# A change to a kernel

A Trainium2 kernel in raw Bass. Each change is traced through the code before it is run; then its result is given, and at the end why.

## The inputs

From the reference program:

~~~python
kernel_name = 'mk_cond_resid_d2_seqx_r8_f7ff6c'
~~~

The reference program's inputs, by name, type and shape:

~~~text
x: float32 [128, 32, 512]
itok_B_78_3631: int32 [128]
itok_B_2_6: int32 [128]
L0_cond_log_dt: float32 [32]
L0_cond_C: float32 [32, 64, 2]
L0_cond_log_A_real: float32 [32, 64]
L0_cond_A_imag: float32 [32, 64]
L0_cond_D: float32 [32]
L1_cond_W_gate: float32 [1376, 512]
L1_cond_W_up: float32 [1376, 512]
L1_cond_W_down: float32 [512, 1376]
L1_cond_A_gate: float32 [1, 16, 16, 512]
L1_cond_B_gate: float32 [1, 16, 1376, 16]
L1_cond_A_up: float32 [1, 16, 16, 512]
L1_cond_B_up: float32 [1, 16, 1376, 16]
L1_cond_A_down: float32 [1, 16, 16, 1376]
L1_cond_B_down: float32 [1, 16, 512, 16]
~~~

## The kernel

This version passes the check below. Parts that the changes do not touch are left out, as marked.

~~~python
from contextlib import ExitStack
import concourse.bass as bass
from concourse import mybir
F32 = mybir.dt.float32
F16 = mybir.dt.float16
I32 = mybir.dt.int32
ALU = mybir.AluOpType
ACT = mybir.ActivationFunctionType
P = 128
NB, NH, NL = 128, 32, 512
NST = 64
FF = 1376
R = 16
NAD = 16
KL = NL // P
FT = (FF + P - 1) // P
FLAST = FF - (FT - 1) * P
FH0 = 6 * P
FH1 = FF - FH0
FHS = [FH0, FH1]
CA, CC = 16, 32
KROW = NL + P
NW = 2 * KL * FF + FT * NL
WD0 = 2 * KL * FF
WCH = WD0 // NH
TB = 8
NT = NB // TB
TOK = TB * NH
Q = TOK // P
assert WD0 % NH == 0 and WCH <= NL
S_X, S_W, S_T, S_ACT, S_T2 = 8.0, 256.0, 4.0, 4.0, 2.0
G_SCALE = S_X * S_W
O_SCALE = S_ACT * S_W
assert S_T * S_W == 0.5 * G_SCALE and S_T2 * S_W == 0.5 * O_SCALE
TWO_PI = 6.283185307179586
TURN = 6.283185
LN2 = 0.6931471805599453
LN2_HI = 0.693145751953125
LN2_LO = LN2 - LN2_HI
MAGIC = 12582912.0
EXP_C = [1 / 5040, 1 / 720, 1 / 120, 1 / 24, 1 / 6, 0.5, 1.0, 1.0]
NLA = 2 * KL * R * NAD // 4
NLB = FF // 2
OFF_B = 4 * NLA
OFF_AD = OFF_B + 8 * NLB
NLD = 4 * FT * R
OFF_BD = OFF_AD + 4 * NLD
def build(nc, xt, wall, lora, par, dvec, length, adapter, out):
    ctx = ExitStack()
    with ctx:
        def sb(name, shape, dt):
            return ctx.enter_context(nc.sbuf_tensor(name, shape, dt))
        def sem(name):
            return ctx.enter_context(nc.semaphore(name))
        krev = nc.dram_tensor("krev", [NH, KROW], F32, kind="Internal").ap()
        a_scr = nc.dram_tensor("a_scr", [NAD, P, 2, 2 * KL * R], F16, kind="Internal").ap()
        b_scr = nc.dram_tensor("b_scr", [NAD, 3, R, 2, FF], F16, kind="Internal").ap()
        ad_scr = nc.dram_tensor("ad_scr", [NAD, P, 2, FT * R], F16, kind="Internal").ap()
        bd_scr = nc.dram_tensor("bd_scr", [NAD, 2, R, 2, NL], F16, kind="Internal").ap()
# ... lines 60 to 90 left out
        adapter_sb = sb("adapter_sb", [1, NB], I32)
        wf = [w_hi[:, :].bitcast(F32), w_lo[:, :].bitcast(F32)]
        NE = CA + CC + 1
        NX = NH * NE
        def tmp(i, n0, shape):
            n = 1
            for s in shape:
                n *= s
            v = wf[i][:, n0:n0 + n]
            if len(shape) == 2:
                v = v.rearrange("p (a b) -> p a b", a=shape[0])
            return v
# ... lines 103 to 117 left out
        lenf = wf[1][:, at1 + 64 + KL * NB + NB:at1 + 64 + KL * NB + 2 * NB]
        at1 += 64 + KL * NB + 2 * NB
        zrow = wf[1][0:NH, at1:at1 + P]
        onehot = wf[1][0:1, at1 + P:at1 + P + CA]
        dval = wf[1][0:1, at1 + P + CA:at1 + P + CA + NH]
        small0 = at1 + P + CA + NH
        s0 = [0]
        def col(n=NH):
            s0[0] += n
            assert small0 + s0[0] <= NW // 2
            return wf[1][:, small0 + s0[0] - n:small0 + s0[0]]
        params = col(5 * NH)
        ex_in = params[:, 0:2 * NH]
        a_im, c_re, c_im = [params[:, i * NH:(i + 1) * NH] for i in (2, 3, 4)]
        ex_k, ex_r, ex_p, ex_o = [col(2 * NH) for _ in range(4)]
        eg_k, eg_r, eg_p, eg_u, eg_o, t_im = [col() for _ in range(6)]
        a_re, d_re, d_im, e_re, e_im, w_re, w_im, den, ct_re, ct_im, u1, u2, coef_p, coef_q = \
            [col() for _ in range(14)]
        ps = ctx.enter_context(nc.psum_tensor("ps", [P, 8, 512], F32))
        s_par = sem("s_par")
        s_x = sem("s_x")
        s_pool = sem("s_pool")
        s_v = sem("s_v")
        s_a = sem("s_a")
        s_k = sem("s_k")
        s_kd = sem("s_kd")
        assert FT % 2 == 1
        HB = 4
        HT = 8
        B_AT = (2, 4)
        AD_AT = 6
        SPLIT_AT = {2: (0, 1), 3: (2,), 4: (3, 4), 5: (5,), 6: (6,), 7: (7, 8), 8: (9,), 9: (10,)}
        BD_AT = (2, 6)
        assert NH // HT * 2 == 8
        s_s = [sem(f"s_s{i}") for i in range(HB)]
        s_r = sem("s_r")
        s_w = [sem(f"s_w{i}") for i in range(HB)]
        s_y = sem("s_y")
        s_ym = sem("s_ym")
        s_x1 = sem("s_x1")
        s_wh = sem("s_wh")
        s_wl = sem("s_wl")
        s_ai = [sem(f"s_ai{i}") for i in range(4)]
        s_ah0 = sem("s_ah0")
        s_al0 = sem("s_al0")
        s_as = sem("s_as")
        s_bi = [sem(f"s_bi{i}") for i in range(2)]
        s_bh = sem("s_bh")
        s_bl = sem("s_bl")
        s_bs = [sem(f"s_bs{i}") for i in range(2)]
        s_adi = sem("s_adi")
# ... lines 169 to 202 left out
        def wait(eng, s, v):
            if not isinstance(v, int) or v > 0:
                eng.wait_ge(s, v)
        block = ctx.enter_context(nc.Block())
        NPAR = 4
        def parts(flat, n):
            return flat[:, 0:2 * n].bitcast(F32), flat[:, 2 * n:3 * n], flat[:, 3 * n:4 * n]
        def piece_a(i):
            return parts(up_lora[:, 2 * FF * i:2 * FF * (i + 1)], NLA)
        def piece_b(blk):
            return parts(up_lora[:, 2 * FF * blk:2 * FF * (blk + 1)], NLB)
        def piece_ad():
            return parts(ad_buf[:].rearrange("p b e k r -> p (b e k r)"), NLD)
        def piece_bd():
            return parts(down_lora[:, :], NL)
        V_STEP = {}
        V_KSB = [0]
        G_STEP = {"exp": 22, "mag": 23, "fac2": 24}
        def vector_part_a(dve, v):
            n = [0]
            def step(ins, name=None):
                n[0] += 1
                ins.then_inc(s_v, 1)
                dve.wait_ge(s_v, n[0])
                if name:
                    V_STEP[name] = n[0]
            def exp_poly(x, k, r, p, o):
                step(v.tensor_scalar(k, x, 1 / LN2, -125.0, ALU.mult, ALU.max))
                step(v.tensor_scalar(k, k, 126.0, MAGIC, ALU.min, ALU.add))
                step(v.tensor_scalar(k, k, MAGIC, None, ALU.subtract))
                step(v.scalar_tensor_tensor(r, k, -LN2_HI, x, ALU.mult, ALU.add))
                step(v.scalar_tensor_tensor(r, k, -LN2_LO, r, ALU.mult, ALU.add))
                step(v.tensor_scalar(p, r, EXP_C[0], None, ALU.mult))
                for c in EXP_C[1:-1]:
                    step(v.scalar_tensor_tensor(p, p, c, r, ALU.add, ALU.mult))
                step(v.tensor_scalar(o.bitcast(I32), k, 127.0, 8388608.0, ALU.add, ALU.mult))
                step(v.scalar_tensor_tensor(o, p, 1.0, o, ALU.add, ALU.mult))
            def bc(x, m):
                return x.unsqueeze(2).to_broadcast([x.shape[0], NH, m])
            dve.wait_ge(s_par, 16 * NPAR)
            exp_poly(ex_in, ex_k, ex_r, ex_p, ex_o)
            dt = ex_o[:, 0:NH]
            step(v.tensor_scalar(a_re, ex_o[:, NH:2 * NH], -1.0, None, ALU.mult))
            step(v.tensor_tensor(d_re, a_re, dt, ALU.mult), "d_re")
            step(v.tensor_tensor(d_im, a_im, dt, ALU.mult))
            step(v.tensor_scalar(t_im, d_im, 1 / TWO_PI, None, ALU.mult))
            dve.wait_ge(s_pool, 13)
            lagb = lags.unsqueeze(1).to_broadcast([P, NH, NE])
            step(v.tensor_tensor(theta, bc(t_im, NE), lagb, ALU.mult))
            step(v.tensor_scalar(turns, theta, MAGIC, None, ALU.add))
            step(v.scalar_tensor_tensor(theta, turns, MAGIC, theta, ALU.subtract, ALU.subtract), "theta")
            top, low = slice(0, NST), slice(NST, 2 * NST)
            step(v.scalar_tensor_tensor(abs_t[:, :, 0:CA + 1], theta[:, :, 0:CA + 1], -1.0, theta[:, :, 0:CA + 1],
                                        ALU.mult, ALU.max), "abs_1")
            step(v.scalar_tensor_tensor(abs_t[top, :, FAC2], theta[top, :, FAC2], -1.0, theta[top, :, FAC2],
                                        ALU.mult, ALU.max), "abs_2")
            step(v.tensor_tensor(u1, a_re, a_re, ALU.mult))
            step(v.tensor_tensor(u2, a_im, a_im, ALU.mult))
            step(v.tensor_tensor(u1, u1, u2, ALU.add))
            step(v.reciprocal(den, u1))
            dve.wait_ge(s_a, 2)
            dve.wait_ge(s_g, G_STEP["exp"])
            step(v.tensor_tensor(e_re, eg_o, cos_t[:, :, STEP], ALU.mult))
            step(v.tensor_tensor(e_im, eg_o, sin_t[:, :, STEP], ALU.mult))
            step(v.tensor_scalar(e_re, e_re, 1.0, None, ALU.subtract))
            step(v.tensor_tensor(u1, e_re, a_re, ALU.mult))
            step(v.tensor_tensor(u2, e_im, a_im, ALU.mult))
            step(v.tensor_tensor(u1, u1, u2, ALU.add))
            step(v.tensor_tensor(w_re, u1, den, ALU.mult))
            step(v.tensor_tensor(u1, e_im, a_re, ALU.mult))
            step(v.tensor_tensor(u2, e_re, a_im, ALU.mult))
            step(v.tensor_tensor(u1, u1, u2, ALU.subtract))
            step(v.tensor_tensor(w_im, u1, den, ALU.mult))
            step(v.tensor_tensor(u1, c_re, w_re, ALU.mult))
            step(v.tensor_tensor(u2, c_im, w_im, ALU.mult))
            step(v.tensor_tensor(ct_re, u1, u2, ALU.subtract))
            step(v.tensor_tensor(u1, c_re, w_im, ALU.mult))
            step(v.tensor_tensor(u2, c_im, w_re, ALU.mult))
            step(v.tensor_tensor(ct_im, u1, u2, ALU.add))
            step(v.tensor_scalar(coef_p[top], ct_re[top], 2.0, None, ALU.mult))
            step(v.tensor_scalar(coef_p[low], ct_im[low], -2.0, None, ALU.mult))
            step(v.tensor_scalar(coef_q[top], ct_im[top], -2.0, None, ALU.mult))
            step(v.tensor_scalar(coef_q[low], ct_re[low], -2.0, None, ALU.mult))
            step(v.tensor_tensor(g1, bc(coef_p, CA), cos_t[:, :, FAC1], ALU.mult))
            step(v.tensor_tensor(g2, bc(coef_q, CA), sin_t[:, :, FAC1], ALU.mult))
            step(v.tensor_tensor(g1, g1, g2, ALU.add))
            dve.wait_ge(s_a, 5)
            step(v.tensor_tensor(g1, g1, mag_t[:, :, FAC1], ALU.mult), "factors")
# ... lines 291 to 300 left out
        def _(dve):
            v = nc.vector
            vector_part_a(dve, v)
            def head(h, j):
                dve.wait_ge(s_y, h + 1)
                v.tensor_tensor(ym[:, j % 2, :], ps[:, j % 2, :], mask.rearrange("p k b -> p (k b)"),
                                ALU.mult).then_inc(s_ym, 1)
                dve.wait_ge(s_wh, h + 1)
                v.scalar_tensor_tensor(w_lo[:, bass.ds(h * WCH, WCH)], wring[:, j % HB, 0:WCH], S_W,
                                       w_hi[:, bass.ds(h * WCH, WCH)], ALU.mult, ALU.subtract).then_inc(s_wl, 1)
                xs = x1[:, :, bass.ds(h, 1), :].rearrange("p k a b -> p k (a b)")
                dve.wait_ge(s_ym, h + 1)
                v.tensor_tensor(xs, xs, ym[:, j % 2, :].rearrange("p (k b) -> p k b", k=KL),
                                ALU.add).then_inc(s_x1, 1)
            def piece_b_lo(g, blk):
                raw, hi, lo = piece_b(blk)
                dve.wait_ge(s_bh, g * 2 + blk + 1)
                v.scalar_tensor_tensor(lo, raw, S_W, hi, ALU.mult, ALU.subtract).then_inc(s_bl, 1)
            def piece_ad_lo(g):
                raw, hi, lo = piece_ad()
                dve.wait_ge(s_adh, g + 1)
                v.scalar_tensor_tensor(lo, raw, S_W, hi, ALU.mult, ALU.subtract).then_inc(s_adl, 1)
            dve.wait_ge(s_x, 16 * (NH // HB))
            with dve.Fori(0, NH // HT) as g:
                for j in range(HT):
                    head(g * HT + j, j)
                    if j in B_AT:
                        piece_b_lo(g, B_AT.index(j))
                    if j == AD_AT:
                        piece_ad_lo(g)
            dve.wait_ge(s_x1, NH)
            def stage_lo(t, par):
                dve.wait_ge(s_xh, t + 1)
                for k in range(KL):
                    v.scalar_tensor_tensor(xstage[:, par, 1, k].rearrange("p b h -> p h b"),
                                           x1[:, k, :, bass.ds(t * TB, TB)], S_X,
                                           xstage[:, par, 0, k].rearrange("p b h -> p h b"),
                                           ALU.mult, ALU.subtract).then_inc(s_xl, 1)
            def lora_pairs(t):
                dve.wait_ge(s_ta, t + 1)
                for b in range(4):
                    rows = slice(32 * b, 32 * b + 32)
                    v.tensor_scalar(sel[rows].rearrange("p (q g) r -> p q (g r)", q=Q),
                                    ps[rows, 7, 0:Q * P].rearrange("p (q n) -> p q n", q=Q)
                                    [:, :, 2 * R * b:2 * R * b + 2 * R],
                                    S_T / G_SCALE, None, ALU.mult).then_inc(s_sel, 1)
                dve.wait_ge(s_sel, (t + 1) * 4)
                v.tensor_copy(val[:, :, 0, :], sel[:]).then_inc(s_val, 1)
                v.tensor_copy(val[:, :, 2, :], sel[:]).then_inc(s_val, 1)
                dve.wait_ge(s_val, t * 3 + 2)
                v.scalar_tensor_tensor(val[:, :, 1, :], sel[:], 1.0, val[:, :, 0, :], ALU.mult,
                                       ALU.subtract).then_inc(s_val, 1)
                dve.wait_ge(s_val, t * 3 + 3)
                wait(dve, s_tp, t)
                for j in range(2):
                    v.tensor_scalar(tt[:, :, j, :], val[:].rearrange("p n e r -> p n (e r)"),
                                    pair_sel[:, j:j + 1], None, ALU.mult).then_inc(s_tt, 1)
            def lora_down(t):
                dve.wait_ge(s_d, (t + 1) * FT)
                wait(dve, s_t2p, t)
                for b in range(4):
                    rows = slice(32 * b, 32 * b + 32)
                    v.tensor_scalar(t2[rows, :, 2 * R * b:2 * R * b + R], ps[rows, 4:6, R * b:R * b + R],
                                    S_T2 / O_SCALE, None, ALU.mult).then_inc(s_t2h, 1)
                dve.wait_ge(s_t2h, (t + 1) * 4)
                for b in range(4):
                    rows = slice(32 * b, 32 * b + 32)
                    v.scalar_tensor_tensor(t2[rows, :, 2 * R * b + R:2 * R * (b + 1)],
                                           ps[rows, 4:6, R * b:R * b + R], S_T2 / O_SCALE,
                                           t2[rows, :, 2 * R * b:2 * R * b + R],
                                           ALU.mult, ALU.subtract).then_inc(s_t2, 1)
            def down_turned(t):
                dve.wait_ge(s_t2p, t + 1)
                wait(dve, s_acc, t)
                v.tensor_copy(t2a[:], ps[:, 6, 0:P].bitcast(F16).rearrange("p (q n) -> p q n", q=Q))\
                    .then_inc(s_t2a, 1)
            def evacuate(t):
                dve.wait_ge(s_acc, t + 1)
                wait(dve, s_out, t * 16)
                v.tensor_scalar(out_sb[:, 1, :], ps[:, 3, :], 1 / O_SCALE, None, ALU.mult).then_inc(s_ev1, 1)
            def block_act(t, par, m):
                n = t * FT + m
                turn = (par + m) % 2
                rows = slice(0, min(P, FF - m * P))
                dve.wait_ge(s_sg, n + 1)
                v.scalar_tensor_tensor(af[rows, turn], ps[rows, turn, TOK:2 * TOK], S_ACT / G_SCALE,
                                       sg[rows, turn], ALU.mult, ALU.mult).then_inc(s_af, 1)
                dve.wait_ge(s_ah, n + 1)
                v.tensor_tensor(act_hl[rows, m, 1], af[rows, turn], act_hl[rows, m, 0],
                                ALU.subtract).then_inc(s_al, 1)
            def piece_bd_lo(i):
                raw, hi, lo = piece_bd()
                dve.wait_ge(s_bdh, i + 1)
                v.scalar_tensor_tensor(lo, raw, S_W, hi, ALU.mult, ALU.subtract).then_inc(s_bdl, 1)
            def down_lo(m):
                dve.wait_ge(s_wh, NH + m + 1)
                v.scalar_tensor_tensor(w_lo[:, WD0 + m * NL:WD0 + (m + 1) * NL], wring[:, m % HB, :], S_W,
                                       w_hi[:, WD0 + m * NL:WD0 + (m + 1) * NL], ALU.mult,
                                       ALU.subtract).then_inc(s_wl, 1)
            def tile(t, par, first, last):
                for m in range(FT):
                    block_act(t, par, m)
                    if first and m in BD_AT:
                        piece_bd_lo(BD_AT.index(m))
                    for d in SPLIT_AT.get(m, ()) if first else ():
                        down_lo(d)
                    if m == 0 and not first:
                        lora_down(t - 1)
                    if m == 1 and not first:
                        down_turned(t - 1)
                    if m == 2 and not first:
                        evacuate(t - 1)
                    if m == 3 and not last:
# ... lines 414 to 427 left out
        def _(act):
            s = nc.scalar
            def piece_a_hi(i):
                raw, hi, _ = piece_a(i)
                act.wait_ge(s_ai[i], 16)
                s.activation(hi, raw, ACT.Copy, scale=S_W).then_inc(s_ah0, 1)
                act.wait_ge(s_ah0, 2 * i + 1)
                s.activation(raw, raw, ACT.Copy, scale=S_W).then_inc(s_ah0, 1)
            def piece_b_hi(g, blk, first):
                raw, hi, _ = piece_b(blk)
                act.wait_ge(s_bi[blk], 16 * (g + 1))
                if not first:
                    act.wait_ge(s_bs[blk], 16 * 3 * g)
                s.activation(hi, raw, ACT.Copy, scale=S_W).then_inc(s_bh, 1)
            def piece_ad_hi(g, first):
                raw, hi, _ = piece_ad()
                act.wait_ge(s_adi, 16 * (g + 1))
                if not first:
                    act.wait_ge(s_ads, 16 * 2 * g)
                s.activation(hi, raw, ACT.Copy, scale=S_W).then_inc(s_adh, 1)
# ... lines 448 to 460 left out
            for i in range(4):
                piece_a_hi(i)
            def head(g, j, first):
                h = g * HT + j
                act.wait_ge(s_s[j % HB], 16 * (2 * g + j // HB + 1))
                if not first:
                    act.wait_ge(s_y, h - 1)
                s.activation(toep[:, j % 2, :], s_ring[:, j % HB, ::-1], ACT.Copy).then_inc(s_r, 1)
                act.wait_ge(s_w[j % HB], 16 * (2 * g + j // HB + 1))
                s.activation(w_hi[:, bass.ds(h * WCH, WCH)], wring[:, j % HB, 0:WCH], ACT.Copy, scale=S_W)\
                    .then_inc(s_wh, 1)
            def heads(g, first):
                for j in range(HT):
                    head(g, j, first and j < 2)
                    if j in B_AT:
                        piece_b_hi(g, B_AT.index(j), first)
                    if j == AD_AT:
                        piece_ad_hi(g, first)
# ... lines 479 to 484 left out
            def stage_hi_first():
                for h0, h1 in ((0, NH - HT), (NH - HT, NH)):
                    act.wait_ge(s_x1, h1)
                    last = s.activation(xstage[:, 0, 0, :, :, h0:h1].rearrange("p k b h -> p k h b"),
                                        x1[:, :, h0:h1, 0:TB], ACT.Copy, scale=S_X)
                last.then_inc(s_xh, 1)
            def stage_hi(t, par):
                wait(act, s_acc, t - 1)
                s.activation(xstage[:, par, 0].rearrange("p k b h -> p k h b"),
                             x1[:, :, :, bass.ds(t * TB, TB)], ACT.Copy, scale=S_X).then_inc(s_xh, 1)
            def pairs_turned(t, par):
                act.wait_ge(s_tp, t + 1)
                wait(act, s_gu, (t - 1) * FT)
                s.activation(t_mov[0:3 * 2 * R, par].rearrange("p g q n -> p (g q n)"),
                             ps[0:3 * 2 * R, 6, 0:2 * P].bitcast(F16), ACT.Copy).then_inc(s_tm, 1)
            def evacuate(t):
                act.wait_ge(s_acc, t + 1)
                wait(act, s_out, t * 16)
                s.activation(out_sb[:, 0, :], ps[:, 2, :], ACT.Copy, scale=1 / O_SCALE).then_inc(s_ev0, 1)
            def block_act(t, par, m):
                n = t * FT + m
                turn = (par + m) % 2
                rows = slice(0, min(P, FF - m * P))
                act.wait_ge(s_gu, n + 1)
                wait(act, s_af, n - 1)
                s.activation(sg[rows, turn], ps[rows, turn, 0:TOK], ACT.Silu, scale=1 / G_SCALE).then_inc(s_sg, 1)
                act.wait_ge(s_af, n + 1)
                wait(act, s_d, n + 1 - FT)
                s.activation(act_hl[rows, m, 0], af[rows, turn], ACT.Copy).then_inc(s_ah, 1)
            def piece_bd_hi(i):
                raw, hi, _ = piece_bd()
                act.wait_ge(s_bdi, 16 * (i + 1))
                wait(act, s_bds, 16 * 4 * i)
                s.activation(hi, raw, ACT.Copy, scale=S_W).then_inc(s_bdh, 1)
            def down_hi(m):
                act.wait_ge(s_w[m % HB], 16 * (NH // HB + m // HB + 1))
                s.activation(w_hi[:, WD0 + m * NL:WD0 + (m + 1) * NL], wring[:, m % HB, :], ACT.Copy,
                             scale=S_W).then_inc(s_wh, 1)
            def tile(t, par, first, last):
                for m in range(FT):
                    block_act(t, par, m)
                    if first and m in BD_AT:
                        piece_bd_hi(BD_AT.index(m))
                    for d in SPLIT_AT.get(m, ()) if first else ():
                        down_hi(d)
                    if m == 2 and not first:
                        evacuate(t - 1)
                    if m == 3 and not last:
                        stage_hi(t + 1, 1 - par)
                    if m == 8 and not last:
                        pairs_turned(t + 1, 1 - par)
            stage_hi_first()
            pairs_turned(0, 0)
            tile(0, 0, True, False)
            with act.Fori(0, (NT - 2) // 2) as g:
                tile(g * 2 + 1, 1, False, False)
                tile(g * 2 + 2, 0, False, False)
            tile(NT - 1, 1, False, True)
            evacuate(NT - 1)
        @block.tensor
        def _(pe):
            mm = nc.tensor.matmul
            pe.wait_ge(s_v, V_STEP["factors"])
            pe.wait_ge(s_g, G_STEP["fac2"])
            for h in range(NH):
                c0 = CC * (h % 16)
                mm(ps[0:CA, 4 + h // 16, c0:c0 + CC], g1[:, h, :], fac2[:, h, :],
                   start=(h % 16 == 0), stop=False, skip_group_check=True)
            for i in range(2):
                last = mm(ps[0:CA, 4 + i, CC - 1::CC], onehot, dval[:, 16 * i:16 * i + 16],
                          start=False, stop=True, skip_group_check=True)
            last.then_inc(s_k, 1)
            def head(h, j, first):
                pe.wait_ge(s_r, h + 1)
                if not first:
                    pe.wait_ge(s_ym, h - 1)
                for lk in range(KL):
                    for mk in range(lk + 1):
                        last = mm(ps[:, j % 2, lk * P:(lk + 1) * P], toep[:, j % 2, (lk - mk) * P:(lk - mk + 1) * P],
                                  x1[:, mk, bass.ds(h, 1), :].rearrange("p a b -> p (a b)"),
                                  start=(mk == 0), stop=(mk == lk))
                last.then_inc(s_y, 1)
            pe.wait_ge(s_x, 16 * (NH // HB))
            for j in range(HB):
                head(j, j, j < 2)
            with pe.Fori(1, NH // HB) as g:
                for j in range(HB):
                    head(g * HB + j, j, False)
            def lora_a(t, par):
                if not (isinstance(t, int) and t == 0):
                    pe.wait_ge(s_xl, (t + 1) * KL)
                pe.wait_ge(s_ga, 16 * TB * (t + 1))
                wait(pe, s_tt, t * 2)
                if isinstance(t, int) and t == 0:
                    pe.wait_ge(s_wl, NH)
                for q in range(Q):
                    for k in range(KL):
                        if isinstance(t, int) and t == 0:
                            pe.wait_ge(s_xl, k + 1)
                        for xe, ae in ((0, 0), (0, 1), (1, 0)):
                            last = mm(ps[:, 7, q * P:(q + 1) * P],
                                      xstage[:, par, xe, k, 4 * q:4 * q + 4, :].rearrange("p b h -> p (b h)"),
                                      a_buf[:, 4 * q:4 * q + 4, ae, k, :],
                                      start=(k == 0 and xe == 0 and ae == 0), stop=(k == KL - 1 and xe == 1))
                last.then_inc(s_ta, 1)
            def turn_pairs(t):
                pe.wait_ge(s_tt, (t + 1) * 2)
                wait(pe, s_t2a, t - 1)
                for g in range(2):
                    for q in range(Q):
                        last = nc.tensor.transpose(ps[0:3 * 2 * R, 6, (g * Q + q) * 64:(g * Q + q) * 64 + 64].bitcast(F16),
                                                   tt[:, q * 2 + g].rearrange("p j n -> p (j n)"), ident[:])
                last.then_inc(s_tp, 1)
            def gate_up(t, par, m, between=None):
                n = t * FT + m
                turn = (par + m) % 2
                f = min(P, FF - m * P)
                wait(pe, s_af, n - 1)
                if m * P == 0:
                    pe.wait_ge(s_gb[0], 16 * TB * (t + 1))
                if m * P == FH0:
                    pe.wait_ge(s_gb[1], 16 * TB * (t + 1))
                half = 1 if m * P >= FH0 else 0
                fo = m * P - half * FH0
                for g in range(2):
                    o = ps[0:f, turn, g * TOK:(g + 1) * TOK]
                    for k in range(KL):
                        c0 = (g * KL + k) * FF + m * P
                        for we, xe in ((0, 0), (0, 1), (1, 0)):
                            w = (w_hi, w_lo)[we]
                            mm(o, w[:, c0:c0 + f], xstage[:, par, xe, k].rearrange("p b h -> p (b h)"),
                               start=(k == 0 and we == 0 and xe == 0), stop=False)
                    if m == 0 and g == 0:
                        if between is not None:
                            between()
                        pe.wait_ge(s_tm, t + 1)
                    for j in range(4):
                        last = mm(ps[0:f, turn, g * TOK + 64 * j:g * TOK + 64 * j + 64],
                                  b_half[half][0:3 * 2 * R, j, g, fo:fo + f],
                                  t_mov[0:3 * 2 * R, par, g, j // 2, 64 * (j % 2):64 * (j % 2) + 64],
                                  start=False, stop=(j == 3))
                last.then_inc(s_gu, 1)
            def down(t, m):
                kf = min(P, FF - m * P)
                pe.wait_ge(s_al, t * FT + m + 1)
                if isinstance(t, int) and t == 0:
                    pe.wait_ge(s_wl, NH + m + 1)
                if m == 0:
                    pe.wait_ge(s_gad, 16 * TB * (t + 1))
                    wait(pe, s_ev0, t)
                    wait(pe, s_ev1, t)
                    wait(pe, s_t2, t * 4)
                for q in range(Q):
                    w = slice(WD0 + m * NL, WD0 + (m + 1) * NL)
                    for ae, we in ((0, 0), (0, 1), (1, 0)):
                        a = act_hl[0:kf, m, ae, q * P:(q + 1) * P]
                        first = m == 0 and ae == 0 and we == 0
                        mm(ps[:, 2 + q, :], a, (w_hi, w_lo)[we][0:kf, w], start=first, stop=False)
                        last = mm(ps[:, 4 + q, 0:4 * R], a, ad_buf[0:kf, 4 * q:4 * q + 4, we, m, :],
                                  start=first, stop=(m == FT - 1 and ae == 1))
                last.then_inc(s_d, 1)
            def turn_down(t):
                pe.wait_ge(s_t2, (t + 1) * 4)
                wait(pe, s_tm, t + 1)
                for q in range(Q):
                    last = nc.tensor.transpose(ps[:, 6, q * 64:q * 64 + 64].bitcast(F16), t2[:, q, :], ident[:])
                last.then_inc(s_t2p, 1)
            def finish(t, par):
                pe.wait_ge(s_t2a, t + 1)
                pe.wait_ge(s_gbd, 16 * TB * (t + 1))
                for q in range(Q):
                    for e in range(2):
                        mm(ps[:, 2 + q, :], t2a[:, q, :], bd_buf[:, q, e, :], start=False, stop=False)
                    for k in range(KL):
                        for e in range(2):
                            last = mm(ps[:, 2 + q, k * P:(k + 1) * P], xstage[:, par, e, k, 4 * q:4 * q + 4, :].rearrange("p b h -> p (b h)"),
                                      ident_x[:], start=False, stop=(k == KL - 1 and e == 1))
                last.then_inc(s_acc, 1)
            def tile(t, par, first, last):
                for m in range(FT):
                    gate_up(t, par, m, (lambda: turn_pairs(0)) if first and m == 0 else None)
                    if not first:
                        if m == 0:
# ... lines 668 to 670 left out
                        if m == 2:
                            finish(t - 1, 1 - par)
                    if m == 6 and not last:
                        lora_a(t + 1, 1 - par)
                    if m == 8 and not last:
                        turn_pairs(t + 1)
                    for d in (DOWN_AT_0 if first else DOWN_AT).get(m, ()):
                        down(t, d)
            DOWN_AT_0 = {8: (0, 1, 2, 3, 4), 9: (5, 6, 7), 10: (8, 9)}
            DOWN_AT = {4: (0, 1, 2), 5: (3, 4), 6: (5,), 7: (6,), 8: (7,), 9: (8,), 10: (9,)}
            lora_a(0, 0)
            tile(0, 0, True, False)
            with pe.Fori(0, (NT - 2) // 2) as g:
                tile(g * 2 + 1, 1, False, False)
                tile(g * 2 + 2, 0, False, False)
            tile(NT - 1, 1, False, True)
            down(NT - 1, FT - 1)
            turn_down(NT - 1)
            finish(NT - 1, 1)
        @block.sync
        def _(sp):
            sp.dma_start(params, par).then_inc(s_par, 16)
            sp.dma_start(dval, dvec.unsqueeze(0)).then_inc(s_par, 16)
            sp.dma_start(leni, length.partition_broadcast(P)).then_inc(s_par, 16)
            sp.dma_start(adapter_sb[:], adapter).then_inc(s_par, 16)
            for i in range(4):
                sp.dma_start(piece_a(i)[0], lora[:, NLA * i:NLA * (i + 1)]).then_inc(s_ai[i], 16)
            for q in range(NH // HB):
                sp.dma_start(x1[:, :, q * HB:(q + 1) * HB, :],
                             xt[:, q].rearrange("p k (h b) -> p k h b", h=HB)).then_inc(s_x, 16)
            for i in range(4):
                sp.wait_ge(s_al0, i + 1)
                for e, src in enumerate(piece_a(i)[1:]):
                    sp.dma_start(a_scr[4 * i:4 * i + 4, :, e, :].rearrange("a p n -> p a n"),
                                 src.rearrange("p (a n) -> p a n", a=4)).then_inc(s_as, 16)
            def indices(t):
                return [sp.value_load(adapter_sb[:, bass.ds(t * TB + j, 1)], min_val=0, max_val=NAD - 1)
                        for j in range(TB)]
            def fetch_a(t, idx):
                wait(sp, s_ta, t)
                for j, a in enumerate(idx):
                    sp.dma_start(a_buf[:, j].rearrange("p e k n -> p e (k n)"),
                                 a_scr[bass.ds(a, 1)].squeeze(0)).then_inc(s_ga, 16)
            def strip_load(h, slot, first):
                if not first:
                    sp.wait_ge(s_r, h - HB + 1)
                sp.dma_start(s_ring[:, slot, :], strip(h)).then_inc(s_s[slot], 16)
            def weight_load(h, slot, first):
                if not first:
                    sp.wait_ge(s_wl, h - HB + 1)
                sp.dma_start(wring[:, slot, 0:WCH], wall[:, bass.ds(h * WCH, WCH)]).then_inc(s_w[slot], 16)
            def strip(h):
                return bass.AP(krev.tensor, h * KROW, [[1, P], [1, NL]])
            def load_b(g, blk, first):
                src = lora[:, bass.ds(g * NLB + OFF_B + 4 * NLB * blk, NLB)]
                if not first:
                    sp.wait_ge(s_bl, g * 2 + blk - 1)
                sp.dma_start(piece_b(blk)[0], src).then_inc(s_bi[blk], 16)
            def store_b(g, blk):
                _, hi, lo = piece_b(blk)
                col = g * NLB
                sp.wait_ge(s_bl, g * 2 + blk + 1)
                for e, src in ((2, lo), (1, hi), (0, hi)):
                    dst = bass.AP(b_scr.tensor, col + (24 * blk + e) * R * 2 * FF,
                                  [[3 * R * 2 * FF, 8], [2 * FF, R], [1, NLB]])
                    sp.dma_start(dst, src).then_inc(s_bs[blk], 16)
            def load_ad(g, first):
                src = lora[:, bass.ds(g * NLD + OFF_AD, NLD)]
                if not first:
                    sp.wait_ge(s_adl, g)
                sp.dma_start(piece_ad()[0], src).then_inc(s_adi, 16)
            def store_ad(g):
                _, hi, lo = piece_ad()
                row = g * (4 * P * 2 * FT * R)
                sp.wait_ge(s_adl, g + 1)
                for e, src in ((1, lo), (0, hi)):
                    dst = bass.AP(ad_scr.tensor, row + e * FT * R, [[2 * FT * R, P], [P * 2 * FT * R, 4], [1, FT * R]])
                    sp.dma_start(dst, src.rearrange("p (a n) -> p a n", a=4)).then_inc(s_ads, 16)
            def heads(g, first):
                for j in range(HT):
                    strip_load(g * HT + j, j % HB, first and j < HB)
                    if not first or j >= HB:
                        weight_load(g * HT + j, j % HB, False)
                    if first and j == HB - 1:
                        fetch_a(0, adapters)
                    if not first:
                        if j in (0, 2):
                            store_b(g - 1, j // 2)
                        if j in (1, 3):
                            load_b(g, j // 2, False)
                        if j == 4:
                            store_ad(g - 1)
                    if j == 5:
                        load_ad(g, first)
            for h in range(HB):
                weight_load(h, h, True)
            sp.wait_ge(s_pool, 1)
            sp.dma_start(krev[:, NL:KROW], zrow).then_inc(s_kd, 16)
            adapters = indices(0)
            sp.wait_ge(s_v, V_KSB[0])
            sp.wait_ge(s_a, 6)
            sp.dma_start(krev[:, 0:NL].rearrange("h (a c) -> a h c", a=CA), ksb[0:CA]).then_inc(s_kd, 16)
            sp.wait_ge(s_as, 16 * 8)
            for blk in range(2):
                load_b(0, blk, True)
            sp.wait_ge(s_kd, 32)
            heads(0, True)
            with sp.Fori(1, NH // HT) as g:
                heads(g, False)
            for blk in range(2):
                store_b(NH // HT - 1, blk)
            for blk in range(2):
                sp.wait_ge(s_bs[blk], 16 * 3 * 4)
            def fetch_b(t, idx, half, prev):
                if prev:
                    sp.wait_ge(s_gu, (t - 1) * FT + (FH0 // P if half == 0 else FT))
                f0 = FH0 * half
                for j, a in enumerate(idx):
                    r0 = 3 * R * (j % 2)
                    sp.dma_start(b_half[half][r0:r0 + 3 * R, j // 2],
                                 b_scr[bass.ds(a, 1), :, :, :, f0:f0 + FHS[half]]
                                 .rearrange("a e r g f -> (a e r) g f")).then_inc(s_gb[half], 16)
            def fetch_ad(t, idx, prev):
                if prev:
                    sp.wait_ge(s_d, t * FT)
                else:
                    sp.wait_ge(s_ads, 16 * 2 * 4)
                for j, a in enumerate(idx):
                    sp.dma_start(ad_buf[:, j].rearrange("p e k n -> p e (k n)"),
                                 ad_scr[bass.ds(a, 1)].squeeze(0)).then_inc(s_gad, 16)
            def fetch_bd(t, idx, prev):
                if prev:
                    sp.wait_ge(s_acc, t)
                else:
                    sp.wait_ge(s_bds, 16 * 4 * 2)
                for j, a in enumerate(idx):
                    r0 = 2 * R * (j % 4)
                    sp.dma_start(bd_buf[r0:r0 + 2 * R, j // 4],
                                 bd_scr[bass.ds(a, 1)].rearrange("a e r g f -> (a e r) g f")).then_inc(s_gbd, 16)
            def load_down(m):
                sp.wait_ge(s_wl, NH + m + 1 - HB)
                sp.dma_start(wring[:, m % HB, :], wall[:, WD0 + m * NL:WD0 + (m + 1) * NL])\
                    .then_inc(s_w[m % HB], 16)
            def store(t):
                sp.wait_ge(s_ev0, t + 1)
                sp.wait_ge(s_ev1, t + 1)
                sp.dma_start(out[bass.ds(t * TOK, TOK), :].rearrange("(q p) n -> p q n", q=Q), out_sb[:])\
                    .then_inc(s_out, 16)
            fetch_b(0, adapters, 0, False)
            store_ad(NH // HT - 1)
            for m in range(HB):
                load_down(m)
            fetch_b(0, adapters, 1, False)
            second = indices(1)
            fetch_a(1, second)
            for m in range(HB, 7):
                load_down(m)
            fetch_ad(0, adapters, False)
            for m in range(7, FT):
                load_down(m)
            fetch_b(1, second, 0, True)
            fetch_bd(0, adapters, False)
            fetch_b(1, second, 1, True)
            fetch_ad(1, second, True)
            fetch_bd(1, second, True)
            with sp.Fori(2, NT) as t:
                idx = indices(t)
                store(t - 2)
                fetch_a(t, idx)
                fetch_b(t, idx, 0, True)
                fetch_b(t, idx, 1, True)
                fetch_ad(t, idx, True)
                fetch_bd(t, idx, True)
            store(NT - 2)
            store(NT - 1)
            sp.wait_ge(s_out, 16 * NT)
        @block.gpsimd
        def _(pool):
            g = nc.gpsimd
            g.memset(zrow, 0.0).then_inc(s_pool, 1)
            g.iota(lags[:, 0:CA], [[-CC, CA]], base=CC * (CA - 1), channel_multiplier=0,
                   allow_small_or_imprecise_dtypes=True).then_inc(s_pool, 1)
            g.iota(lags[:, FAC2], [[-1, CC]], base=CC - 1, channel_multiplier=0,
                   allow_small_or_imprecise_dtypes=True).then_inc(s_pool, 1)
            g.memset(lags[:, STEP:STEP + 1], 1.0).then_inc(s_pool, 1)
            g.iota(ioti.rearrange("p (k b) -> p k b", k=KL), [[P, KL], [0, NB]], base=0, channel_multiplier=1,
                   allow_small_or_imprecise_dtypes=True).then_inc(s_pool, 1)
            g.memset(onehot, 0.0).then_inc(s_pool, 1)
            g.memset(ident[:], 0.0).then_inc(s_pool, 1)
# ... lines 860 to 864 left out
            for m, v in ((ident, 1.0), (ident_x, O_SCALE / S_X)):
                g.affine_select(out=m[:], in_=m[:], compare_op=ALU.not_equal, fill=v, base=0,
                                pattern=[[-1, P]], channel_multiplier=1).then_inc(s_pool, 1)
            g.memset(half_pi[:], TWO_PI / 4).then_inc(s_pool, 1)
            steps = [0]
            def step(ins):
                steps[0] += 1
                ins.then_inc(s_g, 1)
                pool.wait_ge(s_g, steps[0])
# ... lines 874 to 891 left out
            for i in range(4):
                raw, hi, lo = piece_a(i)
                pool.wait_ge(s_ah0, 2 * (i + 1))
                g.tensor_tensor(lo, raw, hi, ALU.subtract).then_inc(s_al0, 1)
            pool.wait_ge(s_y, NH)
            for i in range(2):
# ... lines 898 to 901 left out
                for d in range(2):
                    for e, src in enumerate((hi, lo)):
                        pool.dma_start(bd_scr[8 * i:8 * i + 8, d, :, e, :], src).then_inc(s_bds, 16)
def kernel(x, itok_B_78_3631, itok_B_2_6, L0_cond_log_dt, L0_cond_C, L0_cond_log_A_real, L0_cond_A_imag, L0_cond_D,
           L1_cond_W_gate, L1_cond_W_up, L1_cond_W_down, L1_cond_A_gate, L1_cond_B_gate, L1_cond_A_up,
# ... lines 907 to 910 left out
    def arr(a):
        return np.asarray(a)
    xt = arr(x).transpose(2, 1, 0).reshape(KL, P, NH // 4, 4 * NB).transpose(1, 2, 0, 3)
# ... lines 914 to 932 left out
    par = np.tile(np.concatenate(par, axis=1), (2, 1))
# ... lines 934 to 940 left out
    for name, a in ins.items():
        a = np.ascontiguousarray(a)
        arrays[name] = a
        aps[name] = nc.dram_tensor(name, a.shape, mybir.dt.from_np(a.dtype), kind="ExternalInput").ap()
    y = nc.dram_tensor("y", (NB * NH, NL), F32, kind="ExternalOutput").ap()
# ... lines 946 to 949 left out
~~~

## The check

Each version is built for the chip and then run in the instruction-level simulator with its race detector on. The run must end, and the outputs must be finite and agree with the reference within bounds. A version can fail by a data race, a semaphore race, a deadlock, NaN or inf, wrong values, a read of memory that it has not written, or a refusal by the build. The simulator fills memory that was never written with NaN and refuses most reads of bytes that still belong to an earlier tile.

## Change 1, to the kernel above

~~~diff
--- before.py
+++ after.py
@@ -33,6 +33,8 @@
 O_SCALE = S_ACT * S_W
 assert S_T * S_W == 0.5 * G_SCALE and S_T2 * S_W == 0.5 * O_SCALE
 TWO_PI = 6.283185307179586
+PI_HI = 6.28125
+PI_LO = TWO_PI - PI_HI
 TURN = 6.283185
 LN2 = 0.6931471805599453
 LN2_HI = 0.693145751953125
@@ -136,6 +138,7 @@
         ps = ctx.enter_context(nc.psum_tensor("ps", [P, 8, 512], F32))
         s_par = sem("s_par")
         s_x = sem("s_x")
+        s_x2 = sem("s_x2")
         s_pool = sem("s_pool")
         s_v = sem("s_v")
         s_a = sem("s_a")
@@ -144,6 +147,9 @@
         assert FT % 2 == 1
         HB = 4
         HT = 8
+        X_EARLY = 6
+        X_TURN = X_EARLY * HB // HT
+        assert X_TURN * HT == X_EARLY * HB and NH // HT == X_TURN + 1
         B_AT = (2, 4)
         AD_AT = 6
         SPLIT_AT = {2: (0, 1), 3: (2,), 4: (3, 4), 5: (5,), 6: (6,), 7: (7, 8), 8: (9,), 9: (10,)}
@@ -245,7 +251,11 @@
             step(v.tensor_scalar(a_re, ex_o[:, NH:2 * NH], -1.0, None, ALU.mult))
             step(v.tensor_tensor(d_re, a_re, dt, ALU.mult), "d_re")
             step(v.tensor_tensor(d_im, a_im, dt, ALU.mult))
-            step(v.tensor_scalar(t_im, d_im, 1 / TWO_PI, None, ALU.mult))
+            step(v.tensor_scalar(u1, d_im, 1 / TWO_PI, MAGIC, ALU.mult, ALU.add))
+            step(v.tensor_scalar(u1, u1, MAGIC, None, ALU.subtract))
+            step(v.scalar_tensor_tensor(u2, u1, -PI_HI, d_im, ALU.mult, ALU.add))
+            step(v.scalar_tensor_tensor(u2, u1, -PI_LO, u2, ALU.mult, ALU.add))
+            step(v.tensor_scalar(t_im, u2, 1 / TWO_PI, None, ALU.mult))
             dve.wait_ge(s_pool, 13)
             lagb = lags.unsqueeze(1).to_broadcast([P, NH, NE])
             step(v.tensor_tensor(theta, bc(t_im, NE), lagb, ALU.mult))
@@ -320,14 +330,18 @@
                 raw, hi, lo = piece_ad()
                 dve.wait_ge(s_adh, g + 1)
                 v.scalar_tensor_tensor(lo, raw, S_W, hi, ALU.mult, ALU.subtract).then_inc(s_adl, 1)
-            dve.wait_ge(s_x, 16 * (NH // HB))
-            with dve.Fori(0, NH // HT) as g:
+            def heads(g):
                 for j in range(HT):
                     head(g * HT + j, j)
                     if j in B_AT:
                         piece_b_lo(g, B_AT.index(j))
                     if j == AD_AT:
                         piece_ad_lo(g)
+            dve.wait_ge(s_x, 16 * X_EARLY)
+            with dve.Fori(0, X_TURN) as g:
+                heads(g)
+            dve.wait_ge(s_x2, 16 * (NH // HB - X_EARLY))
+            heads(X_TURN)
             dve.wait_ge(s_x1, NH)
             def stage_lo(t, par):
                 dve.wait_ge(s_xh, t + 1)
@@ -564,10 +578,14 @@
                                   x1[:, mk, bass.ds(h, 1), :].rearrange("p a b -> p (a b)"),
                                   start=(mk == 0), stop=(mk == lk))
                 last.then_inc(s_y, 1)
-            pe.wait_ge(s_x, 16 * (NH // HB))
+            pe.wait_ge(s_x, 16 * X_EARLY)
             for j in range(HB):
                 head(j, j, j < 2)
-            with pe.Fori(1, NH // HB) as g:
+            with pe.Fori(1, X_EARLY) as g:
+                for j in range(HB):
+                    head(g * HB + j, j, False)
+            pe.wait_ge(s_x2, 16 * (NH // HB - X_EARLY))
+            with pe.Fori(X_EARLY, NH // HB) as g:
                 for j in range(HB):
                     head(g * HB + j, j, False)
             def lora_a(t, par):
@@ -695,14 +713,11 @@
             sp.dma_start(adapter_sb[:], adapter).then_inc(s_par, 16)
             for i in range(4):
                 sp.dma_start(piece_a(i)[0], lora[:, NLA * i:NLA * (i + 1)]).then_inc(s_ai[i], 16)
-            for q in range(NH // HB):
+            def x_load(q, s):
                 sp.dma_start(x1[:, :, q * HB:(q + 1) * HB, :],
-                             xt[:, q].rearrange("p k (h b) -> p k h b", h=HB)).then_inc(s_x, 16)
-            for i in range(4):
-                sp.wait_ge(s_al0, i + 1)
-                for e, src in enumerate(piece_a(i)[1:]):
-                    sp.dma_start(a_scr[4 * i:4 * i + 4, :, e, :].rearrange("a p n -> p a n"),
-                                 src.rearrange("p (a n) -> p a n", a=4)).then_inc(s_as, 16)
+                             xt[:, q].rearrange("p k (h b) -> p k h b", h=HB)).then_inc(s, 16)
+            for q in range(X_EARLY):
+                x_load(q, s_x)
             def indices(t):
                 return [sp.value_load(adapter_sb[:, bass.ds(t * TB + j, 1)], min_val=0, max_val=NAD - 1)
                         for j in range(TB)]
@@ -746,13 +761,24 @@
                 for e, src in ((1, lo), (0, hi)):
                     dst = bass.AP(ad_scr.tensor, row + e * FT * R, [[2 * FT * R, P], [P * 2 * FT * R, 4], [1, FT * R]])
                     sp.dma_start(dst, src.rearrange("p (a n) -> p a n", a=4)).then_inc(s_ads, 16)
+            def store_a():
+                for i in range(4):
+                    sp.wait_ge(s_al0, i + 1)
+                    for e, src in enumerate(piece_a(i)[1:]):
+                        sp.dma_start(a_scr[4 * i:4 * i + 4, :, e, :].rearrange("a p n -> p a n"),
+                                     src.rearrange("p (a n) -> p a n", a=4)).then_inc(s_as, 16)
+                sp.wait_ge(s_as, 16 * 8)
+                for blk in range(2):
+                    load_b(0, blk, True)
             def heads(g, first):
                 for j in range(HT):
                     strip_load(g * HT + j, j % HB, first and j < HB)
                     if not first or j >= HB:
                         weight_load(g * HT + j, j % HB, False)
                     if first and j == HB - 1:
-                        fetch_a(0, adapters)
+                        for q in range(X_EARLY, NH // HB):
+                            x_load(q, s_x2)
+                        store_a()
                     if not first:
                         if j in (0, 2):
                             store_b(g - 1, j // 2)
@@ -766,15 +792,14 @@
                 weight_load(h, h, True)
             sp.wait_ge(s_pool, 1)
             sp.dma_start(krev[:, NL:KROW], zrow).then_inc(s_kd, 16)
+            sp.wait_ge(s_par, 16 * NPAR)
             adapters = indices(0)
             sp.wait_ge(s_v, V_KSB[0])
             sp.wait_ge(s_a, 6)
             sp.dma_start(krev[:, 0:NL].rearrange("h (a c) -> a h c", a=CA), ksb[0:CA]).then_inc(s_kd, 16)
-            sp.wait_ge(s_as, 16 * 8)
-            for blk in range(2):
-                load_b(0, blk, True)
             sp.wait_ge(s_kd, 32)
             heads(0, True)
+            fetch_a(0, adapters)
             with sp.Fori(1, NH // HT) as g:
                 heads(g, False)
             for blk in range(2):
~~~

### Trace

1. Hunks in order.
- Constants `PI_HI`, `PI_LO`.
- A new semaphore `s_x2`.
- `X_EARLY = 6`, `X_TURN = 6*4//8 = 3`, and an assert.
- Vector setup: one instruction for `t_im` becomes five, through `u1`, `u2`.
- Vector heads: a loop of 3 turns, then a wait on `s_x2`, then turn 3 unrolled.
- PE heads: split at group 6 with a wait on `s_x2`.
- SP: six `x1` loads on `s_x`. The `a_scr` stores leave the start.
- SP: `store_a` collects those stores, the `s_as` wait and the first two `load_b`. It is called at j == 3 of turn 0, after two late `x1` loads on `s_x2`.
- SP: a new wait on `s_par` before `indices(0)`. `fetch_a(0, adapters)` moves behind `heads(0, True)`.

2. Assert values: NH=32, HB=4, HT=8. `X_TURN * HT` = 24 = `X_EARLY * HB`, and `NH // HT` = 4 = 3+1. Both hold.

3. Are the new operands of the range reduction legal and initialised? `u1` and `u2` come from `col()`, NH columns on all partitions, as `d_im` does. `u1` is written first from `d_im`, and `u2` is written from `u1` and `d_im`. Every `step` increments `s_v` and waits for that count, so each in-place use is ordered on the Vector engine, where the Trainium skill says a same-engine read after write needs the semaphore. The later use `step(v.tensor_tensor(u1, a_re, a_re, ALU.mult))` rewrites both columns, so nothing expects older contents.

4. Is the value still right? `u1` becomes the nearest integer to d_im/2π: adding 12582912 in fp32 rounds to an integer and the next step subtracts it. `u2 = d_im - 6.28125*u1 - PI_LO*u1`, with 6.28125 = 201/32, so the high product is exact for moderate u1. `t_im` thus differs from the old one by a whole number of turns. It is multiplied by `lags`: multiples of 32 up to 480, 31 down to 0, and 1. All are integers, so the product moves by whole turns, which `theta = round - theta` removes. The smaller argument has less rounding error. The magnitude side names `d_re`, which is untouched. Values stay right.

5. Do the four extra steps shift counts awaited elsewhere? Printed consumers use `V_STEP["factors"]` and `V_KSB[0]`, computed from the counter while the vector block is traced, before the PE and SP blocks. `s_a` and `s_g` counts are not altered. Some waits on `s_v` in the omitted parts are unseen; the named entries "d_re", "theta", "abs_1" are there for them.

6. Vector heads. First trip g=0: h=0..7, all in x1 groups q=0,1. Last looped trip g=2: h=16..23, groups 4,5. `dve.wait_ge(s_x, 16 * X_EARLY)` is 96, equal to all increments ever made on `s_x`, so no partial completion can satisfy it. Then `s_x2` >= 32 equals two loads of 16. `heads(3)` gives h=24..31 as Python ints. `bass.ds(h, 1)` with an int is already used by the PE for `head(j, j, j < 2)`, and the remaining arguments are plain integers. `s_bh` waits are 3*2+blk+1 = 7, 8, and `s_adh` is 4, as before. Total `s_x1` is 24+8 = 32, matching `wait_ge(s_x1, NH)`.

7. PE heads. Group 0 is static, groups 1..5 cover h=4..23, groups 6..7 cover h=24..31. j and `j % 2` remain aligned, since every group has four heads, so banks 0 and 1 alternate as before. `pe.wait_ge(s_ym, h - 1)` at h=24 wants 23, produced by vector head 22 before it needs `s_x2`. No cycle there.

8. Do the late `x1` loads collide with running heads? They write head columns 24..31; heads 0..23 read and write columns 0..23. Scalar reads of `x1` begin in `stage_hi_first` behind `s_x1` of 24, for h 0..23, and 32 for the rest. The vector updates of 24..31 follow its own wait on `s_x2`. No printed reader still waits for 128 on `s_x`.

9. SP order and deadlock. SP issues strips 0..3 at j=0..3 with no wait, since `first and j < HB`. The weight loads 0..3 were issued earlier. At j=3 it issues the two x loads and waits for `s_al0` 1..4. Pool produces those after `s_ah0` 2,4,6,8, and Scalar runs `piece_a_hi` 0..3 before its heads. Neither needs a head. Scalar then runs heads 0,1,2 and stops in `piece_b_hi(0, 0)` at `s_bi[0]` >= 16, which `load_b(0, 0, True)` supplies after `s_as`; SP is not waiting on it. At j=4 SP waits for `s_r` >= 1 and `s_wl` >= 1: Scalar head 0 and Vector head 0, fed by `s_x` of 96. It closes.

10. Bytes of `up_lora`: `load_b(0, blk, True)` overwrites pieces a. Before it stand `s_al0` 1..4 (Pool reads finished, and transitively Scalar's in-place writes) and `s_as` >= 128, eight stores of 16. The full count means all stores finished.

11. `fetch_a(0, adapters)` reads `a_scr`. It is now after `heads(0, True)`, which contains the `s_as` wait of 128 on the same SP. Its eight increments reach 128 on `s_ga`, the PE's need at t=0. The next `fetch_a(1, second)` waits for `s_ta` 1. Ordered.

12. Removed waits. The old SP start waited for `s_al0` before everything else. What leaned on it? `adapter_sb`: `indices(0)` now has `sp.wait_ge(s_par, 16 * NPAR)`, four DMAs, 64, so the value load is covered directly. `wring` loads 0..3 may now land during the setup; printed setup temporaries lie in `wf`, the views of `w_hi` and `w_lo`, not in `wring`. The declaration lines are omitted and not guessed at.

13. Heads can now start before Pool finishes the `lo` pieces. Does a head overwrite Pool temporaries in `w_hi`/`w_lo`? Head 0 needs a strip, which needs `s_kd` of 32, hence `ksb`, hence `s_k`, hence the PE's wait on `G_STEP["fac2"]` = 24. Printed Pool work after that touches only `up_lora`. Whether an omitted Pool step comes after 24 cannot be told. DMA reads of `zrow` and `ksb` are completed by `s_kd` 32.

14. `load_ad(0, True)` at j=5 and the turns 1..3 of `store_b`, `load_b` and `store_ad` keep their waits and their order. `s_bs` ends at 16*3*4 per block.

15. Weighing: no fault is found. The riskiest new access is the late `x1` load beside running heads, closed by `dve.wait_ge(s_x2, 16 * (NH // HB - X_EARLY))` and the same wait on the PE. Next is the early start of heads beside Pool's piece work: the chain from `s_kd` to `fac2` as printed covers Pool's temporaries in `w_hi`/`w_lo`, and the piece work touches `up_lora`. The forecast is that the version passes; the residual risk lies in omitted aliases.

Verdict before the run: it passes the check (chance of passing: 84 in 100).

### Result

The version passed the check.

## Why change 1 passed

A near version failed with a data race:

~~~text
RaceCondition: Single-core race (core 0)
READ(adapter_sb) without proper synchronization with prior op WRITE(adapter_sb) that updates s_par to 64, but this READ only waited on s_par >= 0. The prior op is SDMA packets on HWDGE queue of SP (qSPDynamicHW) engines 0 (#3 on engine 0).
Prior Instruction I-4377 :  SP DMACopy out=[dt.int32@adapter_sb_set:[[128, 1], [1, 128]]] in=[dt.int32@adapter_set:[[128, 1], [1, 128]]] queue=qSPDynamicHW mode=Copy oob_is_err=True cce_op=AluOpType.bypass single_packet=False ant_dge_precooked=True  update:S[s_par]+=16
Current Instruction I-4395 :  SP TensorLoad out=[R[SP_tmp_load_adapter_sb_4394]] in=[dt.int32@adapter_sb_set:[[128, 1], [1, 1]]] 
~~~

From that version to this one:

~~~diff
--- before.py
+++ after.py
@@ -793,4 +793,5 @@
             sp.wait_ge(s_pool, 1)
             sp.dma_start(krev[:, NL:KROW], zrow).then_inc(s_kd, 16)
+            sp.wait_ge(s_par, 16 * NPAR)
             adapters = indices(0)
             sp.wait_ge(s_v, V_KSB[0])
~~~

The easiest place to break was the read of `adapter_sb` by `adapters = indices(0)`. `sp.dma_start(adapter_sb[:], adapter)` is the last of four loads on `s_par`, taking it to 64.

The old SP program waited for `s_al0` before `indices(0)`. Pool raises `s_al0` after its setup steps. These likely follow Vector's `dve.wait_ge(s_par, 16 * NPAR)`, but the Pool lines are left out. The change moves those waits into `store_a`, behind `indices(0)`. The added `sp.wait_ge(s_par, 16 * NPAR)` supplies the order directly.

The near version lacks only this line. Its message names the pair: the SP DMACopy into `adapter_sb` that updates `s_par` to 64, and the SP TensorLoad that "only waited on s_par >= 0". Issue by the same engine did not order them. The message shows this, and the Trainium skill's DMA page says that completion is known only at the full semaphore count.

The other moves hold by printed waits. `x1` columns 24 to 31 stand behind `s_x2` of 32 on PE and Vector. `load_b(0, blk, True)` and `fetch_a(0, adapters)` follow `s_as` of 128.

On a chip. No chip run of this version is shown, and a pass in the simulator leaves that open.

The trace in hindsight. The forecast was right. Step 12 decided it: it asked what leaned on the removed waits, named `adapter_sb` and closed it with the `s_par` wait of 64. Step 15 did not rank this read among the riskiest.

Step 3, "rewrites both columns": false. The quoted instruction writes only `u1`; the next one, `step(v.tensor_tensor(u2, a_im, a_im, ALU.mult))`, rewrites `u2`. The conclusion stands.

Step 12, "waited for `s_al0` before everything else": false. Four `s_par` loads, four `piece_a` loads and eight `x1` loads were issued first.

Step 13, "Printed Pool work after that touches only `up_lora`": false. Pool also issues DMAs into `bd_scr` after `pool.wait_ge(s_y, NH)`.

Steps 5, 12 and 13 left doubts on omitted lines: other `s_v` waits, the aliases of `wring` and the Pool steps. The pass settles these for the checker only.

To carry over. When a change moves waits later in a queue's program, list each value load and read that now runs before them, and check that each waits for the full count of the DMA that fills its bytes, or for a signal that follows such a wait, even if the same engine issued that DMA.
